# A change to a kernel

A Trainium2 kernel in raw Bass. Each change is traced through the code before it is run; then its result is given, and at the end why.

## The inputs

From the reference program:

~~~python
kernel_name = 'mk_decoder_preln_d1_seqx_r8_1f55f2'
~~~

The reference program's inputs, by name, type and shape:

~~~text
x: float32 [4, 256, 256]
ctx_512: float32 [4, 1601, 64]
L0_attn_wq: float32 [2048, 256]
L0_attn_wk: float32 [512, 256]
L0_attn_wv: float32 [512, 256]
L0_attn_wo: float32 [256, 2048]
L0_xattn_Wq: float32 [256, 256]
L0_xattn_Wkv_expand: float32 [512, 64]
L0_xattn_Wout: float32 [256, 256]
L0_ffn_w_gate: float32 [256, 1024]
L0_ffn_w_up: float32 [256, 1024]
L0_ffn_w_down: float32 [1024, 256]
~~~

## The kernel

This version passes the check below. Parts that the changes do not touch are left out, as marked.

~~~python
from contextlib import ExitStack
import numpy as np
import concourse.bass as bass
from concourse import mybir
ALU = mybir.AluOpType
ACT = mybir.ActivationFunctionType
AX = mybir.AxisListType
F32 = mybir.dt.float32
F32R = mybir.dt.float32r
BF16 = mybir.dt.bfloat16
P = 128
B, S, D = 4, 256, 256
KT = D // P
TT = S // P
H, KV, HD = 32, 8, 64
R = H // KV
HALF = HD // 2
WIN = 32
QB = 32
NQB = S // QB
WK = QB + WIN
PAIRS = KV // 2
GROUPS = KV // 4
QG = GROUPS * R
RG = QG + GROUPS
XH, XD, L = 16, 16, 64
HG = XH * XD // P
HPT = P // XD
XU0, XU1 = 4, 8
XU = XU0 + XU1
# ... lines 31 to 37 stand in the diff
EARLY_SPLIT = 2
FF = 1024
FC = FF // (4 * P)
EPS = 1e-5
MASKED = -1.0e37
LAG_T, LAG_V = 3, 4
V_BLOCKS = 16 * 2 * 2 * (P // QB)
V_SECOND = V_BLOCKS - 2 * 16
ND = 4
NPT = 4
HEAD = 3
LATE_AT = (2, 4)
LAST_FILL = (13, 15)
X_FILL = {1: 0, 3: 1, 5: 2, 7: 3, 9: 4, 12: 5}
OUT0_AT = 10
IDLE_UNITS = {13: 1, 14: 1}
IDLE = {"scores": 2, "values": 1, "transposes": 1, "gates": 1, "ranks": 3, "last": 1}
HELD_AT = 2
# ... lines 56 to 63 stand in the diff
FFN_USES = [f"{w}{c}{j}" for c in range(FC) for j in range(2) for w in ("gate", "up")]
ORDER = [(u, None, k) for u, k in NEXT_USES]
ORDER += [(u, b, k) for b in range(B) for u, k in USES
          if (b + 1 < B or u not in dict(NEXT_USES)) and (b or u != "v1")]
ORDER = [("v1", 0, k) if u == "late" and b == 0 else (u, b, k) for u, b, k in ORDER]
HELD = B - 2
LAST_USES = [("up10", 1), ("wo0", 0), ("wo1", 0), ("ln20", 2), ("xq0", 1), ("late", 1), ("ln21", 0), ("xq1", 0), ("spread0", 0),
             ("spread1", 2), ("out0", 2), ("out1", 2), ("ln3", 0), ("down", 1)]
ORDER = [o for o in ORDER if o[1] != B - 1 and o[:2] != ("down", HELD)]
ORDER += [(u, HELD if u == "up10" else B - 1, k) for u, k in LAST_USES]
PLACE = {(u, b): (k, sum(o[2] == k for o in ORDER[:n])) for n, (u, b, k) in enumerate(ORDER)}
FFN_ORDER = [(u, b) for b in range(B) for u in FFN_USES if not (b == HELD and u.endswith(("10", "11")))]
n = FFN_ORDER.index((FFN_USES[0], B - 1))
FFN_BANKS = [(o, i % NF) for i, o in enumerate(FFN_ORDER[:n])]
FFN_BANKS += [(("gate10", HELD), 0), (("gate11", HELD), 1), (("up11", HELD), 2)]
FFN_BANKS += [(o, i % NF) for i, o in enumerate(FFN_ORDER[n:])]
FFN_PLACE = {o: (NM + k, sum(l == k for _, l in FFN_BANKS[:i])) for i, (o, k) in enumerate(FFN_BANKS)}
# ... lines 81 to 87 left out
def build(nc, x, ctxT, wqk, wv, wo, xwq, xwk, xwv, xwo, wgu, wd, trig, masks, ident, rowmask, out):
    es = ExitStack()
    with es:
        def sb(name, shape, dt=F32):
            return es.enter_context(nc.sbuf_tensor(name, shape, dt))
        def sem(name):
            return es.enter_context(nc.semaphore(name))
# ... lines 95 to 98 left out
        wv_sb = sb("wv_sb", [P, KT, KV * HD])
# ... lines 100 to 103 left out
        wo_sb = sb("wo_sb", [P, PAIRS, R, D])
# ... lines 105 to 111 left out
        trig_sb = sb("trig_sb", [P, 2, S])
# ... lines 113 to 117 left out
        wcols = KT * 2 * FC * 4 * P // WCHUNKS
# ... lines 119 to 122 left out
        vareps = sb("vareps", [P, 3, TT])
        power = sb("power", [P, 1])
        spare = sb("spare", [P, 1])
        rstd = sb("rstd", [P, 3, TT])
        xn = sb("xn", [P, TT, D])
        xnT = sb("xnT", [P, 2, KT, S])
        x3_hi = sb("x3_hi", [P, KT, S], F32R)
        x3_lo = sb("x3_lo", [P, KT, S], F32R)
        rope = sb("rope", [P, 2, 2, 2, S])
        qs = sb("qs", [P, PAIRS, NQB, R, QB])
# ... lines 133 to 139 stand in the diff
        warm = prob[:, 1, 0:P]
        mx = sb("mx", [P, ND, 8])
# ... lines 142 to 148 stand in the diff
                for t in ((x3_hi, x3_lo) if b + 1 < B else k2p)] for b in range(B)]
        xs_hi, xs_lo = k2p
        v2z = sb("v2z", [P, TT, XH, 2 * XD])
        o2T = sb("o2T", [P, HG, S])
        with nc.sbuf_tensor("work", [P, 16, S], F32) as work:
            pass
        q4 = sb("q4", [P, 2 * TT, HPT // 2, HG, P], F32R)
        k4 = sb("k4", [P, HPT // 2, 2, HG, S], F32R)
        raw = work[:].rearrange("p (c k) s -> p c (k s)", c=WCHUNKS)
        of_rope = [rope[:, k].rearrange("p a c s -> p (a c) s") for k in range(2)]
        hidden = [[work[:, 8:12, :], of_rope[0]] if b == HELD else [work[:, 0:4, :], work[:, 8:12, :]] for b in range(B)]
        mags = [[work[:, 12:16, :], of_rope[1] if b == HELD else work[:, 12:16, :]] for b in range(B)]
        beats = work[:, 4:7, :].bitcast(BF16).rearrange("p a (b s) -> p (a b) s", b=2)
        part_first = xn[:].rearrange("p t d -> p (t d)").bitcast(BF16).rearrange("p (k s) -> p k s", k=4)
        part_late = work[:, 0:2, :].bitcast(BF16).rearrange("p a (b s) -> p (a b) s", b=2)
        held_bf = pT[:].rearrange("p c n -> p (c n)").bitcast(BF16).rearrange("p (k s) -> p k s", s=S)
# ... lines 165 to 177 stand in the diff
        s_whalf = sem("s_whalf")
        s_wsplit = sem("s_wsplit")
        s_xhi = sem("s_xhi")
        s_xlo = sem("s_xlo")
        s_wrest = [sem(f"s_w{n}") for n in ("wo", "xattn", "d")]
        s_wo, s_xw, s_wd = s_wrest
        s_xkv = sem("s_xkv")
        s_xln = sem("s_xln")
        s_xfirst = sem("s_xfirst")
        s_ctx = sem("s_ctx")
        s_zero = sem("s_zero")
        s_cbf = sem("s_cbf")
# ... lines 190 to 197 left out
        s_sums = sem("s_sums")
# ... lines 199 to 202 left out
        s_wraw = [sem(f"s_wraw{k}") for k in range(WCHUNKS // 2)]
# ... lines 204 to 233 left out
        kx = nc.dram_tensor("kx", (2, P, HG * S), F32, kind="Internal").ap()
        qx = nc.dram_tensor("qx", (2, TT, P, HG * P), F32, kind="Internal").ap()
        def bank(name, b):
            k, _ = ring_use(name, b)
            return ps[:, BANKS_M[k] if k < NM else BANK_PT + k - NM, :]
        rank_banks = [ps[:, BANKS_M[k], :].rearrange("p (t n) -> p t n", t=2) for k in (0, 2)]
        def half_banks(name, b):
            return bank(name, b).rearrange("p (t n) -> p t n", t=2)
        def quarter_banks(name, b):
            return bank(name, b).rearrange("p (t n) -> p t n", t=4)
# ... lines 244 to 246 left out
        def wait_drained(eng, name, b):
            k, n = ring_use(name, b)
            eng.wait_ge(s_drained[k], n + 1)
# ... lines 250 to 255 left out
        def weights(g, n=1):
            if g in SPLIT:
                return wq_raw[:, :, SPLIT.index(g):SPLIT.index(g) + n]
            at = g - sum(h < g for h in SPLIT)
            return wqk_sb[:, :, at:at + n]
# ... lines 261 to 264 left out
        def drained(name, b):
            return s_drained[ring_use(name, b)[0]]
# ... lines 267 to 272 left out
        hi_c = [flat(wgu_hi[:])[:, c * wcols:(c + 1) * wcols] for c in range(WCHUNKS)]
        lo_c = [flat(wgu_lo[:])[:, c * wcols:(c + 1) * wcols] for c in range(WCHUNKS)]
        block = es.enter_context(nc.Block())
        @block.sync
        def _(sp):
            def v_blocks(b, tiles=(0, TT), done=s_vb):
                first, last = tiles
                for t in range(first, last):
                    wait_drained(sp, f"v{t}", b)
                for j in range(P // QB):
                    for own in range(2):
                        at = (j + own) // (P // QB)
# ... lines 285 to 295 stand in the diff
                    sp.dma_start(kx[part], k2p[part][:].bitcast(F32).rearrange("p g s -> p (g s)")).then_inc(s_kx, 16)
                sp.wait_ge(s_kx, 32 * n)
                for e in range(2):
                    for c in range(4):
                        sp.dma_start(k4[64 * e + c:64 * e + 64:4, :, e].rearrange("p i g s -> p i (g s)").bitcast(F32),
                                     kx[c // 2].rearrange("(i e d) n -> e d i n", e=2, d=XD)[e]).then_inc(s_k4, 16)
            def cross_queries(b, t):
                n = TT * b + t + 1
                wait_drained(sp, f"xq{t}", b)
# ... lines 305 to 307 left out
                if b == 0:
                    sp.wait_ge(s_wlo, WCHUNKS)
                elif b - 1 != HELD:
                    wait_filled(sp, "down", b - 1)
                for c in range(4):
                    sp.dma_start(q4[c::4, t].bitcast(F32).rearrange("p i g n -> p i (g n)"),
                                 qx[c % 2, t].rearrange("(i m) n -> m i n", m=2 * XD)).then_inc(s_q4[t], 16)
            def latents(b):
                for at in (0, L):
                    sp.dma_start(ctx_sb[at:at + L, :], ctxT[b]).then_inc(s_ctx, 16)
# ... lines 318 to 322 left out
            for g in (QG, QG + 1):
                sp.dma_start(weights(g)[:, :, 0], wqk[:, :, g]).then_inc(s_wk, 16)
            sp.dma_start(trig_sb[:], trig).then_inc(s_trig, 16)
            sp.dma_start(rowmask_sb[:], rowmask).then_inc(s_rows, 16)
            for g in range(0, QG, 2):
                if g == QG // 2:
# ... lines 329 to 338 left out
            for c in range(WCHUNKS // 2):
# ... lines 340 to 344 left out
            sp.wait_ge(s_zero, 2)
# ... lines 346 to 350 left out
            wait_filled(sp, "xk", None)
            latents(1)
            cross_keys(1)
            for b in range(B):
# ... lines 355 to 367 left out
                if b + 2 < B:
                    wait_filled(sp, "xk", b)
# ... lines 370 to 376 left out
        def _(pe):
# ... lines 378 to 381 left out
            def transpose_norm(name, b, n, tiles=range(TT)):
                if 0 in tiles:
                    claim(name, b)
                o = half_banks(name, b)
# ... lines 386 to 394 left out
            def rope_group(name, b, g, halves=(0, 1)):
                if 0 in halves:
                    claim(name, b)
                o = half_banks(name, b)
                for half in halves:
                    if b is not None and g in SPLIT:
                        j = SPLIT.index(g)
                        pe.wait_ge(s_xlo, b + 1)
                        if b == 0:
                            pe.wait_ge(s_wsplit, SPLIT_ORDER.index(g) + 1)
# ... lines 405 to 417 left out
            def v_tile(name, b, t, parts=range(KT)):
                if 0 in parts:
                    claim(name, b)
                for k in parts:
                    mm = pe.matmul(bank(name, b), xnT[:, 0, k, t * P:(t + 1) * P], wv_sb[:, k, :],
# ... lines 423 to 425 left out
            def unit_scores(b, i):
                u = UNITS * b + i
                if u >= 2:
                    if i < 2:
                        pe.wait_ge(s_exp, u - 1)
                    elif i < NQB + 2:
                        pe.wait_ge(s_sub, NQB * b + i - 1)
                    else:
                        pe.wait_ge(s_exp, u - 1)
                o = ps[:, BANK_S + i % 2, :]
                if i < NQB:
                    if i == 0:
                        pe.wait_ge(s_sums, RG * (b + 1))
                        pe.wait_ge(s_kd, GROUPS * (b + 1))
                    at = 0 if i == 0 else WK
                    pe.matmul(o, ident_bf[:], mask_sb[:, at:at + WK].unsqueeze(1).broadcast_to([P, KV, WK]),
                              start=True, stop=False, skip_group_check=True)
                    for p in range(PAIRS):
                        mm = pe.matmul(o[:, p * P:(p + 1) * P], qs[:, p, i].rearrange("p r s -> p (r s)"),
                                       kd[:, p, :, i * QB:i * QB + WK], start=False, stop=(p == PAIRS - 1),
                                       skip_group_check=True)
                else:
                    j = i - NQB
                    if j == 0:
                        pe.wait_ge(s_k4, 128 * (b + 1))
                        pe.wait_ge(s_q4[0], 64 * (b + 1))
                    if b == B - 1 and XU0 <= j < XU0 + 2:
                        wait_drained(pe, f"spread{j - XU0}", b)
                    elif j == XU0:
                        pe.wait_ge(s_q4[1], 64 * (b + 1))
                    tile = 0 if j < XU0 else 1
                    heads = cross_heads(j)
                    n, g, keys = len(heads), heads[0] // HPT, (tile + 1) * P
                    pairs = [h % HPT // 4 * 2 + h % 2 for h in heads[::2]]
                    pe.matmul(o.rearrange("p (g k) -> p g k", g=n)[:, :, tile * P:keys], ident_bf[:],
                              mask_sb[:, 2 * WK:].unsqueeze(1).broadcast_to([P, n, P]), start=True, stop=False,
                              skip_group_check=True)
                    for k, pair in enumerate(pairs):
                        mm = pe.matmul(o[:, 2 * k * keys:2 * (k + 1) * keys], q4[:, tile, pair, g, :],
                                       k4[:, pair, :, g, 0:keys], start=False, stop=(2 * k + 2 == n),
                                       skip_group_check=True)
                mm.then_inc(s_score, 1)
# ... lines 468 to 470 left out
            def unit_transpose(b, i):
# ... lines 472 to 479 left out
                for c in range(4):
                    mm = pe.transpose(ps[:, BANK_PT + i % 2, c * P:(c + 1) * P],
                                      prob[:, i % ND, c * P:(c + 1) * P], ident_sb[:])
                mm.then_inc(s_tr, 1)
            def unit_values(b, i):
                u = UNITS * b + i
                wait_pT(pe, u)
                pT_i = pT[:, i % NPT, :].rearrange("p (c n) -> p c n", c=4)
                if i == (0 if b else P // QB):
                    pe.wait_ge(s_vb, V_SECOND + V_BLOCKS * b)
                if i == 0:
                    if b == 0:
                        pe.wait_ge(s_vfirst, V_BLOCKS)
                    wait_drained(pe, "xk", before(b))
# ... lines 494 to 497 left out
                for p in range(PAIRS):
                    for e in range(2):
                        half, at = slice(64 * e, 64 * e + 64), 64 * (p % 2)
                        mm = pe.matmul(ps[at:at + 64, BANK_O + e, p // 2 * P:(p // 2 + 1) * P],
                                       vb[half, i % (P // QB), i // (P // QB), p, :], pT_i[half, p, :],
                                       start=True, stop=True, skip_group_check=True)
                mm.then_inc(s_av, 1)
            def cross_values(b, units):
# ... lines 506 to 509 left out
                if j == 0:
                    if b == B - 1:
                        wait_drained(pe, "up11", HELD)
                    wait_drained(pe, "xv", before(b))
# ... lines 514 to 517 left out
                for kt in range(tile + 1):
                    for i in units:
                        pT_i = pT[:, i % NPT, :].rearrange("p (c n) -> p c n", c=4)
                        for k, h in enumerate(cross_heads(i - NQB)):
                            quad = h % HPT // 2
                            o = ps[32 * quad:32 * quad + 32, BANK_O, :].rearrange("p (g s) -> p g s", g=HG)
# ... lines 524 to 527 left out
            def window_out(b, t, pair):
# ... lines 529 to 534 left out
                for r in range(R):
                    mm = pe.matmul(half_banks(use, b)[:, 0, :], window_o[t][:, pair, r, :],
                                   wo_sb[:, pair, r, :], start=(pair == 0 and r == 0),
                                   stop=(pair == PAIRS - 1 and r == R - 1))
                if pair == PAIRS - 1:
                    mm.then_inc(filled(use, b), 1)
            def latent_values(b, n=None):
                if n:
                    pe.wait_ge(s_ctx, 32 * n)
                claim("xv", b)
                for t in range(TT):
                    mm = pe.matmul(half_banks("xv", b)[:, t, :], ctx_sb[0:L, t * P:(t + 1) * P], xwv_sb,
                                   start=True, stop=True)
                mm.then_inc(filled("xv", b), 1)
            def latent_keys(b, n=None):
                if n:
                    pe.wait_ge(s_ctx, 32 * n)
                claim("xk", b)
                for g in range(HG):
                    mm = pe.matmul(half_banks("xk", b)[:, g, :], xwk_sb[:, g * P:(g + 1) * P], ctx_sb[L:2 * L, :],
                                   start=True, stop=True)
                mm.then_inc(filled("xk", b), 1)
# ... lines 557 to 571 left out
            def spread_queries(b, half):
# ... lines 573 to 576 left out
                o = half_banks(f"spread{half}", b)
# ... lines 578 to 583 left out
            def cross_out(b, t):
                pe.wait_ge(s_o2T, TT * b + t + 1)
                claim(f"out{t}", b)
                for g in range(HG):
                    mm = pe.matmul(half_banks(f"out{t}", b)[:, 0, :], o2T[:, g, t * P:(t + 1) * P],
                                   xwo_sb[:, g, :], start=(g == 0), stop=(g == HG - 1))
                mm.then_inc(filled(f"out{t}", b), 1)
            def gate_up(b, c, j, parts=("gate", "up")):
                for name in parts:
                    w = ("gate", "up").index(name)
# ... lines 594 to 599 left out
                    for n, (wp, xp, k, m) in enumerate(by_hi + by_lo):
                        if xp is x3_lo and use == "gate00":
                            wait_drained(pe, "ln3", b)
                        mm = pe.matmul(half_banks(use, b)[:, m, :], wp[:, k, w, c * 4 + 2 * j + m, :],
                                       xp[:, k, :], start=(n == 0), stop=(xp is x3_lo and k == KT - 1),
                                       skip_group_check=True)
                    mm.then_inc(filled(use, b), 1)
            def down(b, c, lanes=range(4)):
# ... lines 608 to 613 left out
                for j in lanes:
                    pe.wait_ge(s_kept, 4 * (FC * b + c) + j + 1)
                    for t in range(TT):
                        mm = pe.matmul(half_banks(*use)[:, t, :], hidden[b][c][:, j, t * P:(t + 1) * P],
# ... lines 618 to 621 left out
            def ranks():
# ... lines 623 to 625 left out
                first, second = rank_banks
                pe.matmul(first, ident_bf[:], beats[:, 2:4, :], start=True, stop=False, skip_group_check=True)
                pe.matmul(first, ident_bf[:], beats[:, 4:6, :], start=False, stop=False, skip_group_check=True)
                pe.matmul(first[:, 0, :], ident_bf[:], b01, start=False, stop=True, skip_group_check=True)
                pe.matmul(first[:, 1, :], minus_bf[:], b01, start=False, stop=True, skip_group_check=True)\
# ... lines 631 to 638 left out
            def idle(n, bank=BANKS_M[0]):
                for _ in range(n):
                    pe.matmul(ps[:, bank, 0:S], ident_sb[:], trig_sb[:, 0, :], start=True, stop=True,
                              skip_group_check=True)
            def batch(b, more):
                for i in range(HEAD, NQB + LAG_V):
                    if i < NQB:
                        unit_scores(b, i)
                    if LAG_T <= i < NQB + LAG_T:
                        unit_transpose(b, i - LAG_T)
                    if i == NQB + LAG_V - 1 and more:
                        transpose_norm("ln1", b, 3 * b + 2)
                    if i >= NQB and more:
                        window_out(b, 0, pair=i - NQB)
                    elif NQB <= i < NQB + 3:
# ... lines 654 to 659 left out
                if more:
                    wait_drained(pe, "ln1", b)
                    v_tile("v0", b, 0)
# ... lines 663 to 670 left out
                for p in range(2, PAIRS):
                    window_out(b, 1, pair=p)
                if more:
                    if b:
                        v_tile("v1", b, 1)
                    rope_group("k0", b, QG)
# ... lines 677 to 679 left out
                if more:
                    rope_group("k1", b, QG + 1, halves=(0,))
# ... lines 682 to 684 left out
                if more:
                    rope_group("k1", b, QG + 1, halves=(1,))
                for i in range(XU + LAG_V):
# ... lines 688 to 697 left out
                    elif b and i in LATE_AT:
                        down(b - 1, 1, (0, 1) if i == LATE_AT[0] else (2, 3))
                    elif i in LATE_AT:
                        v_tile("v1", b, 1, (LATE_AT.index(i),))
                    if i < XU:
                        unit_scores(b, NQB + i)
                    if LAG_T <= i < XU + LAG_T:
                        unit_transpose(b, NQB + i - LAG_T)
                    if i in LAST_FILL and more:
                        rope_group("q6", b, 6, halves=(LAST_FILL.index(i),))
# ... lines 708 to 710 left out
                    elif k >= XU0 and k % 2:
# ... lines 712 to 718 left out
                else:
                    rope_group("q7", b, 7, halves=(0,))
                cross_out(b, 1)
                if more:
                    latent_values(b, b + 2)
                    transpose_norm("ln3", b, 3 * b + 4, (0,))
                    rope_group("q7", b, 7, halves=(1,))
# ... lines 726 to 733 left out
                if b == 0:
                    pe.wait_ge(s_wlo, WCHUNKS)
# ... lines 736 to 739 left out
                if b == HELD:
                    unit_scores(b + 1, 0)
                    unit_scores(b + 1, 1)
                    gate_up(HELD, 1, 0, ("up",))
                    unit_scores(b + 1, 2)
                elif more:
                    unit_scores(b + 1, 0)
                    unit_scores(b + 1, 1)
                    down(b, 0, (0, 1))
                    unit_scores(b + 1, 2)
                    down(b, 0, (2, 3))
                else:
# ... lines 752 to 754 left out
                    idle(IDLE["last"], BANK_S)
                    down(b, 1)
            pe.wait_ge(s_warm, 1)
            for _ in range(WARM):
                pe.matmul(ps[:, BANK_O, 0:P], warm, warm, start=True, stop=True)
            pe.wait_ge(s_ident, 16)
            transpose_norm("ln1", None, 1)
            for _ in range(2):
                pe.matmul(ps[:, BANK_O, 0:P], warm, warm, start=True, stop=True)
            wait_drained(pe, "ln1", None)
            pe.wait_ge(s_wk, 16 * GROUPS)
            rope_group("k0", None, QG)
            rope_group("k1", None, QG + 1)
# ... lines 768 to 784 stand in the diff
        def _(dve):
            def row_moments(src, which, n, t, addend=None, b=None):
                m = TT * (n - 1) + t + 1
                if addend:
                    use = f"{addend}{t}"
                    wait_filled(dve, use, b)
                    dve.tensor_tensor(src[:, t, :], half_banks(use, b)[:, 0, :], src[:, t, :], ALU.add)\
                       .then_inc(drained(use, b), 1)
                    wait_drained(dve, use, b)
                dve.bn_stats(stats[:, which, t, :], src[:, t, :]).then_inc(s_stats, 1)
# ... lines 795 to 799 left out
            def normalise(src, which, n, t, prior=None):
# ... lines 801 to 803 left out
                dve.tensor_scalar(xn[:, t, :], src[:, t, :], moments[:, which, t, 0:1],
                                  rstd[:, which, t:t + 1], ALU.subtract, ALU.mult).then_inc(s_xn, 1)
            def rope_group(name, b, n):
# ... lines 807 to 809 left out
                src = half_banks(name, b)
                t = rope[:, (n - 1) % 2]
                dve.tensor_tensor(t[:, 0], src, trig_sb[:, 0:1, :].broadcast_to([P, 2, S]), ALU.mult)
                for at in (0, 64):
                    here = slice(64 - at, P - at)
                    ins = dve.tensor_tensor(t[at:at + 64, 1], src[here],
                                            trig_sb[here, 1:2, :].broadcast_to([64, 2, S]), ALU.mult)
                ins.then_inc(drained(name, b), 1)
            def rope_swapped(name, b, n):
                wait_filled(dve, name, b)
# ... lines 820 to 831 stand in the diff
                u = UNITS * b + i
                g = unit_shape(i)["g"]
                src = ps[:, BANK_S + i % 2, :].rearrange("p (g k) -> p g k", g=g)
                dve.wait_ge(s_score, u + 1)
                if i >= NQB:
                    dve.tensor_reduce(mx[:, i % ND, 0:g], src, AX.X, ALU.max, negate=True).then_inc(s_max, 1)
                    return
                dve.tensor_reduce(mx[:, i % ND, 0:g], src, AX.X, ALU.max).then_inc(s_max, 1)
                dve.wait_ge(s_max, u + 1)
                if u >= ND:
                    dve.wait_ge(s_tr, u - ND + 1)
                dve.tensor_tensor(prob[:, i % ND, :].rearrange("p (g k) -> p g k", g=g), src,
                                  mx[:, i % ND, 0:g].unsqueeze(2).broadcast_to([P, g, 512 // g]),
                                  ALU.subtract).then_inc(s_sub, 1)
            def unit_sum(b, i):
# ... lines 847 to 849 left out
                if i < NQB:
                    dve.tensor_reduce(total[:, i % ND, 0:g],
                                      prob[:, i % ND, :].rearrange("p (g k) -> p g k", g=g),
# ... lines 853 to 857 left out
            def chunk_values(b, c, j):
# ... lines 859 to 861 left out
                dve.tensor_tensor(h, h, half_banks(f"up{c}{j}", b), ALU.mult)\
                   .then_inc(drained(f"up{c}{j}", b), 1)
# ... lines 864 to 871 left out
            def keep(src, b, c, lanes=range(4)):
                for j in lanes:
                    op, least = ((ALU.is_ge, 2.0), (ALU.is_ge, 1.0), (ALU.is_ge, 0.0), (ALU.is_le, 1.0))[j]
                    h = hidden[b][c][:, j, :]
                    dve.scalar_tensor_tensor(h, src[j], least, h, op, ALU.mult).then_inc(s_kept, 1)
# ... lines 877 to 902 left out
            def unit_pT(b, i):
# ... lines 904 to 906 left out
                dve.tensor_copy(pT[:, i % NPT, :], ps[:, BANK_PT + i % 2, :]).then_inc(s_pTv, 1)
# ... lines 908 to 910 left out
            def add_out(use, at, b):
                wait_filled(dve, use, at)
                dve.tensor_tensor(rows[b], half_banks(use, at), rows[b], ALU.add)\
                   .then_inc(drained(use, at), 1)
            def queries_rest(b, t):
# ... lines 916 to 918 left out
                dve.scalar_tensor_tensor(q2p[b][1][:, t], quarter_banks(f"xq{t}", b)[:, 0:HG, :], XD ** -0.5,
                                         q2p[b][0][:, t].bitcast(F32), ALU.mult, ALU.subtract)\
                   .then_inc(drained(f"xq{t}", b), 1)
            def keys_rest(b):
                n = 1 if b is None else b + 2
                dve.wait_ge(s_k2hi, n)
                if n > 1:
                    dve.wait_ge(s_kx, 32 * (n - 1))
                dve.tensor_tensor(k2p[1][:], half_banks("xk", b), k2p[0][:].bitcast(F32), ALU.subtract)\
                   .then_inc(drained("xk", b), 1)
            def next_group(name, b, k):
                rope_group(name, b, RG * (b + 1) + k)
            def first_units(b, prior):
                unit_max(b, 0)
# ... lines 933 to 939 stand in the diff
                    if i < NQB:
                        unit_max(b, i)
                    if i <= NQB:
                        unit_sum(b, i - 1)
                if more:
                    dve.wait_ge(s_xln, 16 * (b + 2))
                    for t in range(TT):
                        row_moments(rows[b + 1], 0, 3 * b + 2, t)
                    if b:
                        add_out("down", b - 1, b - 1)
                    for t in range(TT):
                        normalise(rows[b + 1], 0, 3 * b + 2, t, ("ln3", b - 1) if b else ("ln1", None))
# ... lines 952 to 954 left out
                prior = ("ln1", b) if more else ("ln3", b - 1)
# ... lines 956 to 969 left out
                if more:
                    next_group("k0", b, 1)
# ... lines 972 to 975 left out
                if more:
                    next_group("k1", b, 2)
                for i in range(XU + LAG_V):
                    if i < XU:
                        unit_max(b, NQB + i)
                    if not more and i == 1:
                        for half in range(2):
                            wait_filled(dve, f"spread{half}", b)
                            dve.tensor_copy(q4[:, 1, 2 * half:2 * half + 2].rearrange("p i g n -> p (i g n)"),
                                            bank(f"spread{half}", b)).then_inc(drained(f"spread{half}", b), 1)
# ... lines 986 to 997 left out
                if more:
                    next_group("q6", b, 9)
# ... lines 1000 to 1002 left out
                dve.tensor_tensor(x3_lo[:], half_banks("ln3", b), x3_hi[:].bitcast(F32), ALU.subtract)\
                   .then_inc(drained("ln3", b), 1)
                if more:
                    next_group("q7", b, 10)
# ... lines 1007 to 1022 left out
            dve.memset(v2z[:], 0.0).then_inc(s_zero, 1)
# ... lines 1024 to 1029 left out
            dve.tensor_copy(ident_bf[:], ident_sb[:]).then_inc(s_cbf, 1)
# ... lines 1031 to 1033 left out
            for g in range(QG):
                (rope_swapped if g in SWAPPED else rope_group)(f"q{g}", None, GROUPS + g + 1)
                if g == QG // 2:
                    dve.wait_ge(s_masks, 16)
                    dve.tensor_copy(mask_sb[:], mask_f).then_inc(s_cbf, 1)
            first_units(0, None)
            for b in range(B):
                batch(b, b + 1 < B)
        @block.gpsimd
        def _(pool):
            def inverse_root(which, n, tiles=range(TT)):
                for t in tiles:
                    pool.wait_ge(s_var, TT * (n - 1) + t + 1)
                    pool.tensor_tensor(rstd[:, which, t:t + 1], vareps[:, which, t:t + 1], power[:],
# ... lines 1048 to 1057 stand in the diff
                    cos, sin = (t[:, k].rearrange("p c (u s) -> p c u s", s=QB) for k in (0, 1))
                else:
                    to = cos = t[:, 0]
                    sin = t[:, 1]
                pool.tensor_tensor(to, cos, sin, ALU.add).then_inc(s_sums, 1)
            def unit_norm(b, i):
                u = UNITS * b + i
                g = 8 if i < NQB else (4 if i - NQB < XU0 else 2)
                pool.wait_ge(s_inv, u + 1)
                p = prob[:, i % ND, :].rearrange("p (g k) -> p g k", g=g)
                pool.tensor_tensor(p, p, inv[:, i % ND, 0:g].unsqueeze(2).broadcast_to([P, g, 512 // g]),
                                   ALU.mult).then_inc(s_norm, 1)
# ... lines 1070 to 1073 left out
            def rest_of_weights(n):
                pool.wait_ge(s_whalf, n + 1)
                k = SPLIT.index(SPLIT_ORDER[n])
# ... lines 1077 to 1080 left out
            def batch(b, more):
# ... lines 1082 to 1087 left out
                else:
                    wait_filled(pool, "q2", HELD)
                    pool.memset(spread[:].bitcast(F32), 0.0).then_inc(s_spread, 1)
                n = 3 * b + (3 if more else 2)
                if b == 0:
                    pool.wait_ge(s_xn, TT * 2)
                    for k in range(EARLY_SPLIT):
# ... lines 1095 to 1097 left out
                if b == 0:
                    pool.wait_ge(s_xn, TT * 2 + 1)
                    for c in range(NQB - LATE + 1, WCHUNKS):
                        split_weights(c)
                    for k in range(EARLY_SPLIT, len(SPLIT) - 1):
# ... lines 1103 to 1107 left out
                if more:
                    next_group(b, "k0", 1)
                    next_group(b, "k1", 2)
# ... lines 1111 to 1117 left out
                if more:
                    next_group(b, "q6", 9)
                inverse_root(2, n + 1, (1,))
                if more:
                    next_group(b, "q7", 10)
# ... lines 1123 to 1128 left out
            pool.memset(k4[:, 2:].bitcast(F32), 0.0).then_inc(s_zero, 1)
            for g in range(GROUPS):
                rope_sums(f"k{g}", None, g + 1)
            for g in range(QG):
# ... lines 1133 to 1136 left out
        def _(act):
            def copy_norm(name, b, which):
                wait_filled(act, name, b)
                act.activation(xnT[:, which], half_banks(name, b), ACT.Copy)\
                   .then_inc(drained(name, b), 1)
            def round_rows(b):
                act.wait_ge(s_kx, 32 * (b + 1))
                wait_drained(act, "ln1", b)
                act.activation(xs_hi[:], xnT[:, 0], ACT.Copy).then_inc(s_xhi, 1)
            def half_weights(n):
                k = SPLIT.index(SPLIT_ORDER[n])
# ... lines 1148 to 1154 stand in the diff
                    ins = act.activation(kd[:, 2 * G:2 * G + 2, e, WIN:], rope[:, (n - 1) % 2, 0], ACT.Copy,
                                         scale=rowmask_sb[:, HPT + e:HPT + e + 1])
# ... lines 1157 to 1162 stand in the diff
                ins.then_inc(s_swap, 1)
            def cross_norm(b, t):
                wait_filled(act, f"ln2{t}", b)
                act.activation(xnT[:, 1, :, t * P:(t + 1) * P], quarter_banks(f"ln2{t}", b)[:, 0:KT, :], ACT.Copy)\
                   .then_inc(drained(f"ln2{t}", b), 1)
            def cross_queries(b, t):
                wait_filled(act, f"xq{t}", b)
                if b == B - 1:
                    act.wait_ge(s_kx, 32 * B)
                act.activation(q2p[b][0][:, t], quarter_banks(f"xq{t}", b)[:, 0:HG, :], ACT.Copy,
                               scale=XD ** -0.5).then_inc(s_q2hi, 1)
            def unit_exp(b, i):
                u = UNITS * b + i
                if i < NQB:
                    act.wait_ge(s_sub, NQB * b + i + 1)
                    act.activation(prob[:, i % ND, :], prob[:, i % ND, :], ACT.Exp, scale=HD ** -0.5)\
                       .then_inc(s_exp, 1)
                    return
                act.wait_ge(s_max, u + 1)
                act.wait_ge(s_tr, u - ND + 1)
                g = 4 if i - NQB < XU0 else 2
                k = 512 // g
                for h in range(g):
                    ins = act.activation(prob[:, i % ND, h * k:(h + 1) * k],
                                         ps[:, BANK_S + i % 2, h * k:(h + 1) * k], ACT.Exp,
                                         bias=mx[:, i % ND, h:h + 1], accum_out=total[:, i % ND, h:h + 1])
                ins.then_inc(s_exp, 1)
            def unit_pT(b, i):
# ... lines 1191 to 1194 left out
                act.activation(pT[:, i % NPT, :], ps[:, BANK_PT + i % 2, :], ACT.Copy).then_inc(s_pT, 1)
            def unit_out(b, i):
                act.wait_ge(s_av, UNITS * b + i + 1)
                n = NQB // TT
                o = window_o[i // n][:, :, :, i % n * QB:(i % n + 1) * QB].rearrange("p (e c) r s -> p e c r s", e=2)
                act.activation(o, ps[:, BANK_O:BANK_O + 2, 0:2 * P].rearrange("p e (c r s) -> p e c r s", c=PAIRS // 2, r=R),
                               ACT.Copy).then_inc(s_oT, 1)
            def cross_outputs(b, t):
                act.wait_ge(s_av, UNITS * b + NQB + (XU0, XU)[t])
                tile = slice(t * P, (t + 1) * P)
                act.activation(o2T[:, :, tile], ps[:, BANK_O, :].rearrange("p (g s) -> p g s", g=HG)[:, :, tile],
                               ACT.Copy).then_inc(s_o2T, 1)
            def latent_keys(b):
                wait_filled(act, "xk", b)
                if b is not None:
                    act.wait_ge(s_kx, 32 * (b + 1))
                act.activation(k2p[0][:], half_banks("xk", b), ACT.Copy).then_inc(s_k2hi, 1)
            def latent_values(b):
                wait_filled(act, "xv", b)
                src = half_banks("xv", b).rearrange("p t (h e d) -> p t h e d", h=XH // 2, e=2)
                for e in range(2):
                    for t in range(TT):
                        ins = act.activation(v2z[:, t, e::2, e * XD:(e + 1) * XD], src[:, t, :, e, :], ACT.Copy)
                ins.then_inc(drained("xv", b), 1)
            def round_weights(c):
                act.wait_ge(s_wraw[c // 2], 16)
                act.activation(hi_c[c], raw[:, c, :], ACT.Copy).then_inc(s_whi, 1)
            def gate(b, c, j):
                use = f"gate{c}{j}"
                wait_filled(act, use, b)
                act.activation(hidden[b][c][:, 2 * j:2 * j + 2, :], half_banks(use, b), ACT.Silu)\
                   .then_inc(drained(use, b), 1)
# ... lines 1227 to 1232 left out
            def batch(b, more):
                for i in range(HEAD, NQB + LAG_V):
                    if i == NQB + LAG_V - 1 and more:
                        copy_norm("ln1", b, 0)
                    if LAG_T <= i < NQB + LAG_T:
                        unit_pT(b, i - LAG_T)
                    if i == NQB and b and not more:
                        for j in range(2):
                            magnitudes(HELD, 0, j)
                    if i >= LAG_V:
# ... lines 1243 to 1250 stand in the diff
                    v_copy("v0", b, 0)
                    round_rows(b)
                    if b == 0:
                        half_weights(EARLY_SPLIT)
                for t in range(TT):
                    if not more and t == 0:
                        for j in range(2):
                            gate(HELD, 1, j)
                        act.activation(spare[:], power[:], ACT.Exp)
                    cross_norm(b, t)
                    if not more and t == 0:
# ... lines 1262 to 1264 left out
                        for c in range(2):
                            ins = act.activation(spread[:, :, 1 + 2 * c:1 + P:4],
                                                 ident_sb[:].rearrange("p (i m) -> p i m", m=2 * XD), ACT.Copy)
                        ins.then_inc(s_spread, 1)
                    cross_queries(b, t)
                    if b == 0 and t == 0:
                        for k in range(EARLY_SPLIT + 1, len(SPLIT)):
                            half_weights(k)
                    if more:
                        if t:
                            keys(0, RG * (b + 1) + 1)
                        elif b:
                            v_copy("v1", b, 1)
                for i in range(XU + LAG_T):
                    if i >= LAG_T and (more or i >= XU0 + LAG_T):
                        unit_pT(b, NQB + i - LAG_T)
                    if i < XU:
                        unit_exp(b, NQB + i)
                    if i == 0 and more:
                        keys(1, RG * (b + 1) + 2)
                    if b == 0 and i == LATE_AT[1]:
                        v_copy("v1", b, 1)
# ... lines 1287 to 1292 left out
                act.activation(x3_hi[:], half_banks("ln3", b), ACT.Copy).then_inc(s_x3hi, 1)
# ... lines 1294 to 1299 left out
                if more:
                    unit_exp(b + 1, 0)
                    latent_keys(b)
                    for i in range(1, HEAD):
                        unit_exp(b + 1, i)
                    if b != HELD:
                        wait_filled(act, "down", b)
            copy_norm("ln1", None, 0)
            act.wait_ge(s_rows, 16)
            for G in range(GROUPS):
# ... lines 1310 to 1328 stand in the diff
    inv_freq = (1.0 / np.float32(10000.0) ** (np.arange(0, HD, 2, dtype=np.float32) / np.float32(HD)))
    angle = np.arange(S, dtype=np.float32)[:, None] * inv_freq.astype(np.float32)[None, :]
    cos, sin = np.cos(angle).T, np.sin(angle).T
    trig = np.tile(np.stack([cos, sin], axis=1), (4, 1, 1)).astype(np.float32)
    trig[P // 2:, 1] *= -1
    q, k = np.arange(QB)[:, None], np.arange(WK)[None, :]
    hidden = (k > WIN + q) | (k < q)
    first = hidden | (k < WIN)
    later = np.arange(P)[None, :] > np.arange(P)[:, None]
    masks = np.concatenate([np.tile(first, (R, 1)), np.tile(hidden, (R, 1)), later], axis=1)
    masks = np.where(masks, MASKED, 0.0).astype(np.float32)
    heads = np.arange(P)[:, None] // XD == np.arange(HPT)[None, :]
    of_pair = np.arange(P)[:, None] // QB % 2 == np.arange(2)[None, :]
    rowmask = np.concatenate([heads, of_pair], axis=1).astype(np.float32)
    return trig, masks, np.eye(P, dtype=np.float32), rowmask
def kernel(x, ctx_512, L0_attn_wq, L0_attn_wk, L0_attn_wv, L0_attn_wo, L0_xattn_Wq, L0_xattn_Wkv_expand,
# ... lines 1345 to 1348 left out
    q = a(L0_attn_wq).reshape(GROUPS, 2, 2, R, 2, HALF, D).transpose(6, 0, 3, 1, 4, 2, 5).reshape(D, QG, 2, P)
# ... lines 1350 to 1355 left out
    arrays = {
        "x": a(x),
        "ctxT": a(ctx_512)[:, :S].transpose(0, 2, 1),
        "wqk": by_k(np.concatenate([q, k], axis=1)),
        "wv": by_k(a(L0_attn_wv).T),
        "wo": a(L0_attn_wo).T.reshape(2, 2, 2, R, HD, D).transpose(1, 4, 2, 0, 3, 5).reshape(P, PAIRS, R, D),
# ... lines 1362 to 1374 left out
    args["out"] = nc.dram_tensor("out_0", (B, S, D), F32, kind="ExternalOutput").ap()
# ... lines 1376 to 1378 left out
~~~

## The check

Each version is built for the chip and then run in the instruction-level simulator with its race detector on. The run must end, and the outputs must be finite and agree with the reference within bounds. A version can fail by a data race, a semaphore race, a deadlock, NaN or inf, wrong values, a read of memory that it has not written, or a refusal by the build. The simulator fills memory that was never written with NaN and refuses most reads of bytes that still belong to an earlier tile.

## Change 1, to the kernel above

~~~diff
--- before.py
+++ after.py
@@ -31,7 +31,9 @@
 WCHUNKS = 8
 LATE = 4
 WARM = 10
-SWAPPED = (2, 3, 4, 5, 6)
+SWAPPED = (2, 3, 4, 5, 6, 7)
+V0_AFTER = 7
+ROUNDED = 4
 UNITS = NQB + XU
 SPLIT = (3, 4, 5, 6, 7, 8, 9)
 SPLIT_ORDER = [g for g in SPLIT if g >= QG] + [g for g in SPLIT if g < QG]
@@ -56,8 +58,8 @@
 BANK_S, BANK_PT, BANK_O, BANKS_M = 0, 2, 4, (6, 7, 5)
 NM = 3
 NF = 3
-NEXT_USES = [("ln1", 0), ("k0", 1), ("k1", 2), ("q0", 0), ("q1", 1), ("q2", 2), ("q3", 0), ("v0", 1), ("q4", 2), ("q5", 0),
-             ("q6", 1), ("q7", 2), ("v1", 0), ("xv", 1), ("xk", 2)]
+NEXT_USES = [("ln1", 0), ("k0", 1), ("k1", 2), ("q0", 0), ("q1", 1), ("q2", 2), ("q3", 0), ("q4", 1), ("q5", 2), ("q6", 0),
+             ("q7", 1), ("v0", 2), ("v1", 0), ("xv", 1), ("xk", 2)]
 USES = [("wo0", 0), ("ln1", 1), ("v0", 1), ("wo1", 0), ("ln20", 2), ("xq0", 1), ("v1", 2), ("k0", 1), ("ln21", 0),
         ("k1", 2), ("xq1", 0), ("q0", 1), ("late", 0), ("q1", 2), ("q2", 1), ("q3", 0), ("q4", 2), ("out0", 1), ("q5", 0),
         ("out1", 1), ("q6", 2), ("q7", 0), ("xv", 2), ("ln3", 1), ("xk", 2), ("down", 1)]
@@ -133,7 +135,7 @@
         window_o = [qs[:, :, t * NQB // TT:(t + 1) * NQB // TT].rearrange("p c u r s -> p c (u r s)")
                     .rearrange("p c (r n) -> p c r n", r=R) for t in range(TT)]
         kd = sb("kd", [P, PAIRS, 2, WIN + S])
-        v_sb = sb("v_sb", [P, TT, KV * HD])
+        v_sb = sb("v_sb", [P, TT, 2, PAIRS, HD])
         vb = sb("vb", [P, P // QB, TT, PAIRS, HD])
         prob = sb("prob", [P, ND, 512])
         mask_f = prob[:, 0, 0:2 * WK + P]
@@ -142,7 +144,6 @@
         total = sb("total", [P, ND, 8])
         inv = sb("inv", [P, ND, 8])
         pT = sb("pT", [P, NPT, 512])
-        swaps = dict(zip(SWAPPED, (prob[:, 1], prob[:, 2], prob[:, 3], pT[:, 0], pT[:, 1])))
         ctx_sb = sb("ctx_sb", [2 * L, S])
         k2p = [sb("k2_hi", [P, HG, S], F32R), sb("k2_lo", [P, HG, S], F32R)]
         q2p = [[t[:].rearrange("p k s -> p (k s)").rearrange("p (t g n) -> p t g n", t=TT, g=HG)
@@ -165,13 +166,13 @@
         held_beats, held_part, held_wins = held_bf[:, 0:6, :], held_bf[:, 6:10, :], held_bf[:, 10:14, :]
         wins = o2T[:].rearrange("p g s -> p (g s)").bitcast(BF16).rearrange("p (k s) -> p k s", k=4)
         ps = es.enter_context(nc.psum_tensor("ps", [P, 8, 512], F32))
+        swaps = {g: ps[:, n % 5, :] for n, g in enumerate(SWAPPED)}
         s_ident = sem("s_ident")
         s_trig = sem("s_trig")
         s_masks = sem("s_masks")
         s_rows = sem("s_rows")
         s_warm = sem("s_warm")
         s_swap = sem("s_swap")
-        s_swapped = sem("s_swapped")
         s_wk = sem("s_wk")
         s_wq = [sem(f"s_wq{k}") for k in range(QG // 2)]
         s_wv = sem("s_wv")
@@ -285,11 +286,11 @@
                         if first + at == TT:
                             continue
                         for e in range(2):
-                            src = v_sb[j * QB:(j + 1) * QB, first:min(last, TT - at), :]
-                            src = src.rearrange("p t (c e d) -> p (t c) e d", e=2, d=HD)
+                            src = v_sb[j * QB:(j + 1) * QB, first:min(last, TT - at), e]
                             to = 64 * e + WIN * (1 - own)
                             dst = vb[to:to + QB, (j + own) % (P // QB), first + at:min(last + at, TT)]
-                            sp.dma_start(dst.rearrange("p t c d -> p (t c) d"), src[:, :, e, :]).then_inc(done, 16)
+                            sp.dma_start(dst.rearrange("p t c d -> p t (c d)"), src.rearrange("p t c d -> p t (c d)"))\
+                              .then_inc(done, 16)
             def cross_keys(n):
                 wait_drained(sp, "xk", n - 2 if n > 1 else None)
                 for part in range(2):
@@ -768,17 +769,18 @@
             for g in range(QG):
                 pe.wait_ge(s_wq[g // 2], 16 if (g in SPLIT) == (g ^ 1 in SPLIT) else 32)
                 rope_group(f"q{g}", None, g)
-                if g == QG // 2 - 1:
+                if g == V0_AFTER:
                     pe.wait_ge(s_wv, 16)
                     v_tile("v0", None, 0)
             v_tile("v1", None, 1)
+            pe.wait_ge(s_cbf, 2)
+            pe.wait_ge(s_zero, 2)
+            unit_scores(0, 0)
+            unit_scores(0, 1)
             pe.wait_ge(s_xkv, 16 * 2)
             latent_values(None, 1)
+            unit_scores(0, 2)
             latent_keys(None)
-            pe.wait_ge(s_cbf, 2)
-            pe.wait_ge(s_zero, 2)
-            for i in range(HEAD):
-                unit_scores(0, i)
             for b in range(B):
                 batch(b, b + 1 < B)
         @block.vector
@@ -820,12 +822,11 @@
                 free_ring(dve, n)
                 g = int(name[1:])
                 t = rope[:, (n - 1) % 2]
+                dve.tensor_tensor(t[:, 0], half_banks(name, b), trig_sb[:, 0:1, :].broadcast_to([P, 2, S]), ALU.mult)
                 dve.wait_ge(s_swap, SWAPPED.index(g) + 1)
-                dve.tensor_tensor(t[:, 0], half_banks(name, b), trig_sb[:, 0:1, :].broadcast_to([P, 2, S]), ALU.mult)\
-                   .then_inc(drained(name, b), 1)
                 other = swaps[g].rearrange("p (c s) -> p c s", c=2)
                 dve.tensor_tensor(t[:, 1], other, trig_sb[:, 1:2, :].broadcast_to([P, 2, S]), ALU.mult)\
-                   .then_inc(s_swapped, 1)
+                   .then_inc(drained(name, b), 1)
             def unit_shape(i):
                 return dict(g=8 if i < NQB else (4 if i - NQB < XU0 else 2))
             def unit_max(b, i):
@@ -933,7 +934,7 @@
                 for i in range(1, HEAD):
                     unit_max(b, i)
                     unit_sum(b, i - 1)
-                    if i == 1:
+                    if i == (1 if b else HEAD - 1):
                         keys_rest(prior)
             def batch(b, more):
                 for i in range(HEAD, NQB + LAG_V):
@@ -1048,10 +1049,7 @@
                                        ALU.pow).then_inc(s_rstd, 1)
             def rope_sums(name, b, n):
                 g = int(name[1:])
-                if b is None and name[0] == "q" and g in SWAPPED:
-                    pool.wait_ge(s_swapped, SWAPPED.index(g) + 1)
-                else:
-                    wait_drained(pool, name, b)
+                wait_drained(pool, name, b)
                 t = rope[:, (n - 1) % 2]
                 if name[0] == "q":
                     to = qs[:, 2 * (g // R):2 * (g // R) + 2, :, g % R, :]
@@ -1148,7 +1146,8 @@
                 act.activation(wq_hi[:, :, k], wq_raw[:, :, k], ACT.Copy).then_inc(s_whalf, 1)
             def v_copy(name, b, t):
                 wait_filled(act, name, b)
-                act.activation(v_sb[:, t, :], bank(name, b), ACT.Copy).then_inc(drained(name, b), 1)
+                act.activation(v_sb[:, t], bank(name, b).rearrange("p (c e d) -> p e c d", e=2, d=HD), ACT.Copy)\
+                   .then_inc(drained(name, b), 1)
             def keys(G, n):
                 act.wait_ge(s_sums, n)
                 for e in range(2):
@@ -1157,6 +1156,8 @@
                 ins.then_inc(s_kd, 1)
             def swap_halves(name, b, g):
                 wait_filled(act, name, b)
+                if SWAPPED.index(g) >= 5:
+                    wait_drained(act, f"q{SWAPPED[SWAPPED.index(g) - 5]}", b)
                 for at in (0, 64):
                     to = swaps[g][at:at + 64, :].rearrange("p (c s) -> p c s", c=2)
                     ins = act.activation(to, half_banks(name, b)[64 - at:P - at], ACT.Copy, scale=-1.0)
@@ -1243,8 +1244,10 @@
                         unit_out(b, i - LAG_V)
                     if i < NQB:
                         unit_exp(b, i)
-                    if b == 0 and HEAD <= i < HEAD + EARLY_SPLIT:
-                        half_weights(i - HEAD)
+                    if b == 0 and HEAD <= i < HEAD + WCHUNKS - ROUNDED:
+                        round_weights(ROUNDED + i - HEAD)
+                    elif b == 0 and i < HEAD + WCHUNKS - ROUNDED + EARLY_SPLIT:
+                        half_weights(i - HEAD - (WCHUNKS - ROUNDED))
                     elif b and more and NQB <= i < NQB + 2:
                         magnitudes(b - 1, 1, i - NQB)
                 if more:
@@ -1310,19 +1313,19 @@
                 keys(G, G + 1)
             for g in SWAPPED:
                 swap_halves(f"q{g}", None, g)
-                if g == QG // 2 - 1:
+                if g == V0_AFTER:
                     v_copy("v0", None, 0)
-            for c in range(WCHUNKS):
+            for c in range(ROUNDED):
                 round_weights(c)
+            v_copy("v1", None, 1)
             act.wait_ge(s_ident, 16)
             act.activation(minus_bf[:], ident_sb[:], ACT.Copy, scale=-1.0).then_inc(s_minus, 1)
-            v_copy("v1", None, 1)
+            unit_exp(0, 0)
             act.wait_ge(s_zero, 2)
             latent_values(None)
-            unit_exp(0, 0)
+            unit_exp(0, 1)
             latent_keys(None)
-            for i in range(1, HEAD):
-                unit_exp(0, i)
+            unit_exp(0, 2)
             for b in range(B):
                 batch(b, b + 1 < B)
 def constants():
~~~

### Trace

1. The hunks in order.
 - Constants: `SWAPPED` gains 7; `V0_AFTER = 7` and `ROUNDED = 4` are new.
 - `NEXT_USES`: v0 moves behind q7, so q4..q7 and v0 take ring slots 1, 2, 0, 1, 2.
 - `v_sb` becomes [P, TT, 2, PAIRS, HD].
 - `swaps` leaves SBUF `prob`/`pT` for PSUM banks `n % 5`; `s_swapped` is removed.
 - `v_blocks` slices the new `v_sb` by e.
 - PE: v0 follows q7, and the first scores interleave with `latent_values` and `latent_keys`.
 - DVE `rope_swapped`: the cosine product moves above the `s_swap` wait, and the drained increment moves to the second product.
 - DVE `first_units`: `keys_rest` moves to i = 2 for b = 0.
 - Pool `rope_sums` always waits for drained.
 - ACT: `v_copy` permutes; `swap_halves` gains a wait; four `round_weights` move into batch 0; the opening order changes.

2. Ring order. For the None stage the slots are ln1 0, k0 1, k1 2, q0 0, q1 1, q2 2, q3 0, q4 1, q5 2, q6 0, q7 1, v0 2, v1 0, xv 1, xk 2. PE issues q0..q7, v0, v1, xv, xk, the same order within each slot. `BANKS_M = (6, 7, 5)`, so q2 is in bank 5, q3 in 6, q4 in 7 and q7 in 7. None of these is among swap banks 0..4. The counts in `PLACE` come from the list itself.

3. Shapes of v. `v_copy` turns a 512-column bank into [P, 2, 4, 64], matching `v_sb[:, t]`. In `v_blocks`, for tiles (0, 2), j = 0, own = 0, the source is [32, 2, 4, 64], viewed as [32, 2, 256]; the destination `vb[to:to+32, 0, 0:2]` is viewed the same. For own = 1 and j = 3, at = 1 and both sides have one tile. Head h = 2c + e reaches pair c, half e, as before. The number of DMAs is unchanged, so `V_BLOCKS` still holds.

4. Swap slots. g = 2..6 take banks 0..4, and g = 7 has index 5, so bank 0 again. Does g = 7 overwrite data that DVE still reads for g = 2? `if SWAPPED.index(g) >= 5` makes ACT wait for q2's drained, which now rides on the product that reads `other`. That closes the reuse. ACT writes F32 to PSUM, a legal 4-byte write, and DVE's second product has one PSUM input and one SBUF input, also legal. The warm matmuls in `BANK_O` (4) precede q6 on PE, and ACT writes bank 4 only after q6 is filled; matmuls complete in program order, so this is ordered.

5. Do the first scores overwrite a live swap? `unit_scores(0, 0)` waits `s_sums >= RG * 1` = 10. The tenth sum is q7's, and Pool now takes it after `wait_drained` on q7, which covers DVE's read of bank 0. Bank 1 (q3) is older still. The transposes into banks 2 and 3 and the values into 4 follow these scores. No overwrite is left open there.

6. The moved wait in `rope_swapped`. For q2, PE increments filled on slot 2. ACT's `swap_halves` has `wait_filled(act, name, b)` and then reads `half_banks(name, b)[64 - at:P - at]`, bank 5, all four quadrants over its two activations. DVE does `wait_filled`, `free_ring`, and then `dve.tensor_tensor(t[:, 0], half_banks(name, b), ...)`, which also reads bank 5 on all 128 partitions. Before the change, `dve.wait_ge(s_swap, SWAPPED.index(g) + 1)` stood above that product, so ACT had finished with the bank. Now it stands below. Does anything else order the two?

7. For q2, `free_ring` concerns the `rope` ring, whose consumers are the earlier sums; q2's swap cannot be among them. ACT waits on nothing from DVE for q2..q6: the new drained wait applies only at index 5 and names q2, not q7's own product. For q3 (bank 6), q4 (7), q5 (5), q6 (6) and q7 (7) the pattern repeats: both engines are released by the same PE increment and read the same bank. Neither precedes the other.

8. Is a read against a read harmless here? The Trainium skill, on the PSUM page, states that ScalarE and VectorE accessing one bank × quadrant at once raises PSUM_COLLISION, reads against reads included, and that colliding readers mostly get wrong data. The other printed pairs keep apart: ACT's `latent_keys` read is followed by `s_k2hi`, on which `keys_rest` waits, and the cross-score exponent waits `s_max` before reading the score bank. So the q stage has six unordered accesses to a PSUM bank.

9. Can timing hide it? ACT goes through keys(0) and keys(1) before q2, and DVE through q0 and q1; the two drift relative to each other, but no semaphore fixes it. Six groups follow one another, each released to both engines by one increment, so an overlap in some group is likely.

10. Opening order, for a deadlock. PE: scores 0, scores 1, xv, scores 2 (needs `s_sub >= 1`), xk. DVE: max 0, max 1, sum 0, max 2, sum 1, `keys_rest`. ACT: exp 0, `latent_values`, exp 1, `latent_keys`, exp 2. Score 2 needs only max 0's subtraction. Sum 1 needs exp 1, which needs xv filled before score 2. xk needs slot 2 free, meaning v0 drained, done early by ACT. `keys_rest` needs `s_k2hi`, set before exp 2. No cycle appears.

11. Rounding. ACT rounds 0..3 early, then 4..7 at i = 3..6, then half weights 0 and 1 at i = 7, 8 (8 < 3 + 4 + 2). `s_whi` still rises in chunk order. The printed Pool tail starts at c = 5 after the loop; the earlier Pool splits and the raw loads are in left-out lines, so nothing is asserted of them.

12. Weighing. Layouts, swap slot reuse and opening order hold. The fault is the cosine product reading the ring bank while ACT may read it for the swap. It sits in the prologue and precedes every output. The forecast is a PSUM bank conflict between ACT and DVE, reported as a race; what would spare it is a checker that ignores two reads.

Verdict before the run: it fails with a data race (chance of passing: 27 in 100).

### Result

The version failed with a data race.

~~~text
PsumBankConflict: PSUM bank conflict (core 0): DVE READ(ps) and the earlier Activation READ(ps) both use PSUM bank 5, partitions 0-31, and nothing orders them: the earlier instruction is Activation instruction #7 and engine DVE is only synchronized with Activation instructions through #5.
Prior Instruction I-4753 : ACT Activation out=[dt.float32@ps_set+262144:[[4096, 64], [1, 512]]] in=[dt.float32@ps_set+2560:[[4096, 64], [1, 512]], 0, -1, 0] func=ActivationFunctionType.Copy  update:S[s_swap]++1
Current Instruction I-3191 : DVE TensorTensor wait:S[s_sums]>=3 out=[dt.float32@rope_set:[[2048, 128], [1, 512]]] in=[dt.float32@ps_set+2560:[[4096, 128], [1, 512]], dt.float32@trig_sb_set:[[512, 128], [0, 2], [1, 256]]] op=AluOpType.mult 
~~~

## Trying a fix

Steps 6 and 7 found this fault. The Activation read of bank 5, partitions 0-31, is the first half of q2's `swap_halves`; the DVE TensorTensor is q2's cosine product, whose wait `s_sums>=3` leaves Activation instruction #7 uncovered. Restoring the `s_swap` wait above it orders all six groups.

~~~diff
--- before.py
+++ after.py
@@ -823,6 +823,6 @@
                 g = int(name[1:])
                 t = rope[:, (n - 1) % 2]
+                dve.wait_ge(s_swap, SWAPPED.index(g) + 1)
                 dve.tensor_tensor(t[:, 0], half_banks(name, b), trig_sb[:, 0:1, :].broadcast_to([P, 2, S]), ALU.mult)
-                dve.wait_ge(s_swap, SWAPPED.index(g) + 1)
                 other = swaps[g].rearrange("p (c s) -> p c s", c=2)
                 dve.tensor_tensor(t[:, 1], other, trig_sb[:, 1:2, :].broadcast_to([P, 2, S]), ALU.mult)\
~~~

Each `s_swap` increment follows both Activation reads of the group's ring bank, so both DVE products then come after them. The drained increment stays on the second product, and no count changes. The swap of q7 waits only for q2's drained, so no cycle forms. The remaining risk is a fault hidden behind this one, in the moved `round_weights` calls or the new opening order, where some lines are left out. A pass is more likely than not. Chance of passing: 77 in 100.

The patched version passed the check.

The pass confirms that the restored `s_swap` wait clears the reported conflict and shows no second fault; the patched version was not run on a chip. It cures the fault and gives up the cosine product's overlap with `swap_halves`. "the first half of q2's `swap_halves`" is wrong: output offset 262144 is partition 64, the second activation. "waits only for q2's drained" omits q7's own `wait_filled`.

## Why change 1 failed

The rule that decides the case is on the Trainium skill's PSUM page and in the message: two engines may not use one bank × quadrant together, two reads included. Before the change, the `s_swap` wait stood above the cosine product and kept DVE off the bank until ACT had read it. A chip would be harmed when the reads overlap: `PSUM_COLLISION`, status 1004, and mostly wrong data for the readers (not run).

The trace in hindsight. The trace reached the real cause, and its verdict of a data race held. Steps 6 and 7 decided it, and step 8 supplied the rule that two reads also conflict.

Step 12's doubt, a checker that ignores two reads, is settled: it reports them. The likelihood of overlap in step 9 was a guess, and no run measured it. Step 11 left the earlier Pool splits and the raw loads open, in left-out lines. The pass of the patched version, which keeps the `v_sb` layout, the reused swap bank and the new opening order, agrees with steps 3, 4 and 10 in the simulator only; no run tested those hunks alone.

To carry over. When a wait is moved below an instruction, list every access it ordered, not only the data the next line needs. If the other engine touches the same PSUM bank and quadrant, even two reads need an order.
